# A change to a kernel

A Trainium2 kernel in raw Bass. Each change is traced through the code before it is run; then its result is given, and at the end why.

## The inputs

From the reference program:

~~~python
kernel_name = 'mk_seq_preln_d1_jaxref_r4_762ed8'
~~~

The reference program's inputs, by name, type and shape:

~~~text
L0_attn_x: float32 [8, 512, 256]
L0_attn_fWin: float32 [256, 1160]
L0_attn_fconvw: float32 [4, 1, 640]
L0_attn_fconvb: float32 [640]
L0_attn_fdtb: float32 [8]
L0_attn_fAlog: float32 [8]
L0_attn_fD: float32 [8]
L0_attn_fnormw: float32 [512]
L0_attn_fWout: float32 [512, 256]
L0_attn_bWin: float32 [256, 1160]
L0_attn_bconvw: float32 [4, 1, 640]
L0_attn_bconvb: float32 [640]
L0_attn_bdtb: float32 [8]
L0_attn_bAlog: float32 [8]
L0_attn_bD: float32 [8]
L0_attn_bnormw: float32 [512]
L0_attn_bWout: float32 [512, 256]
L0_attn_Wo: float32 [512, 256]
L0_attn_bo: float32 [256]
L0_ffn_W: float32 [256, 256]
L0_ffn_b: float32 [256]
L0_ffn_V_r: float32 [256, 32]
L0_ffn_C: float32 [256, 32]
~~~

## The kernel

This version passes the check below. Parts that the changes do not touch are left out, as marked.

~~~python
from contextlib import ExitStack
import concourse.bass as bass
from concourse import mybir
F32 = mybir.dt.float32
F32R = mybir.dt.float32r
ALU = mybir.AluOpType
ACT = mybir.ActivationFunctionType
P = 128
NB, T, D = 8, 512, 256
DI, NS, NH, HP = 512, 64, 8, 64
KW = 4
DPROJ = 2 * DI + 2 * NS + NH
Q = 128
NC = T // Q
# ... lines 15 to 20 stand in the diff
COLS = [2 * DI] + [DI + P * t for t in range(KI)] + [P * t for t in range(KI)]
NCONV = 1 + KI
NT = len(COLS)
WIN = [slice(DI, 2 * DI + 2 * NS), slice(0, DI)]
ORDER = [list(range(NC)), list(reversed(range(NC)))]
# ... lines 26 to 36 stand in the diff
        n = START.index(name)
        return n % 2, n // 2
    if phase == "loop":
        n = len(START) + LOOP.index(name)
        return n % 2, it * (len(LOOP) // 2) + n // 2
    n = len(START) + (NB - 1) * len(LOOP) + LAST.index(name)
    return n % 2, n // 2
def build(nc, x, consts, selcol, win, convw, convb, dtb, alog, dskip, normw, woutT, wo, bo, ffT, ffb, vrT, cT, out):
    with ExitStack() as ctx:
        def sb(name, shape, dt=F32):
            return ctx.enter_context(nc.sbuf_tensor(name, shape, dt))
        def sem(name):
            return ctx.enter_context(nc.semaphore(name))
        cst = sb("cst", [P, 4, P])
        ident, upto, since, ones = (cst[:, i, :] for i in range(4))
# ... lines 52 to 78 left out
        NCH = NC * NH
        v, na, e, u1, du, dd, rq, r2, r3 = (sb(n, [P, NC, 2 * NH]) for n in "v na e u1 du dd rq r2 r3".split())
        lnu, r1 = na, dd
        ss = sb("ss", [P, 2, NC])
# ... lines 83 to 92 left out
        dt_t = ot[0:4 * NH, 0:2, :].rearrange("p c n -> p (c n)")
        dt, adt, al = (sb(n, [P, 2, NC, NH]) for n in "dt adt al".split())
        s_all = sb("s_all", [P, 2, 2, NC, NH])
        wd = sb("wd", [P, 2, NCH])
        w_end = sb("w_end", [P, 2, NCH])
        e_end = sb("e_end", [P, 2, NC, KI])
        xc = sb("xc", [P, NCONV, T])
        xs = sb("xs", [P, 2, KI, T])
        bcm = sb("bcm", [P, 2, T])
# ... lines 102 to 110 stand in the diff
        hst = sb("hst", [P, NC - 1, KI, HP])
        hs = sb("hs", [P, KI, HP])
# ... lines 113 to 116 left out
        NW = DPROJ - NH
        raw_w = [[yg[:, 0].rearrange(flat)[:, 0:NW], yg[:, 1].rearrange(flat)[:, 0:NW]],
                 [xs[:, 1].rearrange(flat)[:, 0:NW], sz[:, 1].rearrange(flat)[:, 0:NW]]]
# ... lines 120 to 128 left out
        pj, py, mi = banks("pj", 3), banks("py", 2), banks("mi", 2)
        gm, = banks("gm", 1)
        tail_t, tail_f = [pj[1], pj[2], py[1], gm], [py[0], pj[0], mi[0], mi[1]]
        def ring(name, n=2):
            return [sem(f"{name}_full{i}") for i in range(n)], [sem(f"{name}_free{i}") for i in range(n)]
        pj_full, pj_free = ring("pj", 3)
        py_full, py_free = ring("py")
        mi_full, mi_free = ring("mi")
        (passed, i_loaded, c_loaded, v_loaded, f_loaded, setup_done, wdt_hi_ready, wdt_lo_ready, a_exp, x_loaded,
         ln1_stats, ln1_mv, ln1_ve, ln1_rstd, xn_ready, xnt_hi_ready, xres_ready, na_ready, e_ready, u_ready, ln_ready,
         r_ready, al_ready, wd_ready, w_ready, conv_first,
         bc_ready, xs_ready, xw_ready, m_ready, c2_ready, hs_ready, yg_ready, sq_step,
         sqsum_ready, ms_ready, rms_ready, ln2_stats, ln2_mv, ln2_ve, ln2_rstd, xn2_ready,
         otb_ready, out_stored) = (sem(n) for n in (
            "passed i_loaded c_loaded v_loaded f_loaded setup_done wdt_hi_ready wdt_lo_ready a_exp x_loaded "
            "ln1_stats ln1_mv ln1_ve ln1_rstd xn_ready xnt_hi_ready xres_ready na_ready e_ready u_ready ln_ready "
            "r_ready al_ready wd_ready w_ready conv_first bc_ready "
            "xs_ready xw_ready m_ready c2_ready hs_ready yg_ready sq_step sqsum_ready ms_ready rms_ready "
            "ln2_stats ln2_mv ln2_ve ln2_rstd xn2_ready otb_ready out_stored").split())
        last_sq = sem("last_sq")
        du_ready, dd_ready, rq_ready, r1_ready, r2_ready = (sem(n) for n in "du_ready dd_ready rq_ready r1_ready r2_ready".split())
        dt_ready, adt_ready = [sem("dt_ready_f"), sem("dt_ready_b")], [sem("adt_ready_f"), sem("adt_ready_b")]
# ... lines 151 to 156 stand in the diff
        sq_added = sem("sq_added")
        decayed, bounded = sem("decayed"), sem("bounded")
        gm_full, gm_ready = sem("gm_full"), sem("gm_ready")
        conv_step = [None, sem("conv_step1"), sem("conv_step2")]
        end_mixed, end_sums, end_ms, end_rms, end_res, end_stats, end_mv, end_var, end_rstd, end_shift = (sem(n) for n in (
            "end_mixed end_sums end_ms end_rms end_res end_stats end_mv end_var end_rstd end_shift").split())
        end_turned, end_copied, end_fed, end_bias, end_out, end_added = (sem(n) for n in (
            "end_turned end_copied end_fed end_bias end_out end_added").split())
        g_loaded = sem("g_loaded")
        x_first = [sem(f"x_first{c}") for c in range(NC)]
        r_loaded = sem("r_loaded")
        ln1_shift, ln2_shift = sem("ln1_shift"), sem("ln2_shift")
        w_loaded = [[sem(f"w_loaded_{s}{g}") for g in range(2)] for s in "fb"]
        w_hi_ready = [[sem(f"w_hi_ready_{s}{g}") for g in range(2)] for s in "fb"]
        w_lo_ready = [[sem(f"w_lo_ready_{s}{g}") for g in range(2)] for s in "fb"]
        cc_loaded = [sem("cc_loaded_f"), sem("cc_loaded_b")]
# ... lines 173 to 178 left out
        LANES = [slice(0, HP), slice(HP, P)]
        MEMBERS = [slice(0, 4, 3), slice(1, 3)]
        def alone(eng):
            eng.sem_inc(passed, 1)
        block = ctx.enter_context(nc.Block())
        @block.sync
        def _(sp):
# ... lines 186 to 223 left out
            def copy_c(b, d):
                sp.wait_ge(bc_ready, 2 * b + d + 1)
                for dst in (cc[0:NS, d, :], cc[NS:P, d, :], cz[0:NS, :]):
                    sp.dma_start(dst, bcm[NS:P, d, :]).then_inc(cc_loaded[d], 16)
            def put_rows(phase, it, b, d):
                bank, used = misc_use(phase, it, f"{d}ST")
                sp.wait_ge(mi_free[bank], used + 2)
# ... lines 231 to 236 stand in the diff
                for c in range(NC):
                    sp.dma_start(rows_dram[d, 1, :, Q * c:Q * c + Q], s_rows[NH * c:NH * c + NH, d, 1, :]).then_inc(decays_stored, 16)
            def pair_done(b, d, p):
                if not (isinstance(b, int) and b == d == 0):
                    bank, used = py_use(b - 1 + d, 1 - d, p)
                    sp.wait_ge(py_full[bank], used + 1)
                    alone(sp)
            def repeat_heads(b, d, p):
                if isinstance(b, int) and b == d == p == 0:
                    for n in range(2 * KI + 1):
                        bank, used = misc_use("start", 0, f"w{n}")
                        sp.wait_ge(mi_full[bank], used + 1)
                    bank, used = misc_use("start", 0, f"w{2 * KI}")
                    sp.wait_ge(mi_free[bank], used + 2)
# ... lines 251 to 278 left out
            def opening():
# ... lines 280 to 299 left out
                load_x("start", 0, 1)
# ... lines 301 to 306 stand in the diff
                repeat_decays(0, 0, 0)
                repeat_heads(0, 0, 2)
                repeat_heads(0, 0, 3)
                put_rows("start", 0, 0, 1)
# ... lines 311 to 316 stand in the diff
                repeat_decays(0, 1, 1)
# ... lines 318 to 323 left out
            def turn(it, more):
                if more:
                    load_x("loop", it, it + 2)
# ... lines 327 to 332 stand in the diff
                repeat_decays(it + 1, 0, 2)
                repeat_heads(it + 1, 0, 1)
                repeat_heads(it + 1, 0, 2)
                repeat_decays(it + 1, 0, 3)
                repeat_heads(it + 1, 0, 3)
                copy_c(it + 1, 1)
                put_rows("loop", it, it + 1, 1)
# ... lines 340 to 345 stand in the diff
                repeat_heads(it + 1, 1, 1)
                store("loop", it, it, 1)
                store("loop", it, it, 2)
                repeat_heads(it + 1, 1, 2)
                store("loop", it, it, 3)
                repeat_heads(it + 1, 1, 3)
                repeat_decays(it + 1, 1, 2)
                repeat_decays(it + 1, 1, 3)
            opening()
            with sp.Fori(0, NB - 2) as it:
                turn(it, True)
            turn(NB - 2, False)
            for c in range(NC):
                sp.wait_ge(end_out, c + 1)
                sp.dma_start(out[NB - 1, Q * c:Q * c + Q, :], ot[:, c, :]).then_inc(out_stored, 16)
            sp.wait_ge(out_stored, 16 * NC * NB + 1)
        @block.tensor
        def _(pe):
            def misc(phase, it, name):
                bank, used = misc_use(phase, it, name)
                pe.wait_ge(mi_free[bank], used + 1)
                return mi[bank], mi_full[bank]
            def fold(n):
                if n == 0:
                    pe.wait_ge(g_loaded, 16 * 6)
                ps, full = misc("start", 0, f"w{n}")
                if n < 2 * KI:
                    d, t = divmod(n, KI)
                    for m in range(KD):
                        mm = pe.matmul(ps[:, 0:D], raw_woutT[:, 2 * d + m, P * t:P * t + P], raw_wo[:, 2 * d + m, :],
                                       start=(m == 0), stop=(m == KD - 1))
                else:
                    for k in range(KD):
                        mm = pe.matmul(ps[:, D * k:D * k + D], raw_vrT[:, P * k:P * k + P], raw_cT, start=True, stop=True)
                mm.then_inc(full, 1)
            def norm_transposed(phase, it, b):
                pe.wait_ge(xn_ready, NC * b + NC)
                for k in range(KD):
                    ps, full = misc(phase, it, f"a{k}")
# ... lines 385 to 387 left out
            def released(phase, it, name):
                bank, used = misc_use(phase, it, name)
                pe.wait_ge(mi_free[bank], used + 2)
# ... lines 391 to 394 left out
            def three_passes(ps, hi, lo):
                for k in range(KD):
                    pe.matmul(ps[:], hi(k), xnt_hi[:, k, :], start=(k == 0), stop=False)
                    pe.matmul(ps[:], hi(k), xnt_lo[:, k, :], start=False, stop=False)
                    mm = pe.matmul(ps[:], lo(k), xnt_hi[:, k, :], start=False, stop=(k == KD - 1))
# ... lines 400 to 408 left out
            def dt_project(phase, it):
                if phase == "start":
                    pe.wait_ge(wdt_lo_ready, 1)
                ps, full = misc(phase, it, "dtm")
                for k in range(KD):
                    pe.matmul(ps[:], wdt_both[:, k, :], xnt_hi[:, k, :], start=(k == 0), stop=False)
                    mm = pe.matmul(ps[:], wdt_both[:, k, :], xnt_lo[:, k, :], start=False, stop=(k == KD - 1))
                mm.then_inc(full, 1)
            def dt_transposed(phase, it):
                released(phase, it, "dtm")
                alone(pe)
                ps, full = misc(phase, it, "dtt")
                alone(pe)
                for c in range(NC):
                    mm = pe.transpose(ps[:, 4 * NH * c:4 * NH * (c + 1)], dt_t[:, Q * c:Q * c + Q], ident[0:4 * NH, 0:4 * NH])
                mm.then_inc(full, 1)
            def sums(phase, it, b, d):
                pe.wait_ge(al_ready, 2 * b + d + 1)
                ps, full = misc(phase, it, f"{d}S")
                av = al[:, d].rearrange("p c h -> p (c h)")
                pe.matmul(ps[:, 0:NCH], tri[d], av, start=True, stop=True)
                pe.matmul(ps[:, NCH:2 * NCH], ones, av, start=True, stop=True).then_inc(full, 1)
            def s_transposed(phase, it, b, d):
                released(phase, it, f"{d}S")
# ... lines 433 to 452 stand in the diff
                for c in range(NC):
                    mm = pe.matmul(gm[:, Q * c:Q * c + Q], bcm[:, d, Q * c:Q * c + Q], cz[:, Q * c:Q * c + Q],
                                   start=True, stop=True)
# ... lines 456 to 479 stand in the diff
                pairs = (2 * two, 2 * two + 1)
                bank = [py_use(b, d, p)[0] for p in pairs]
                if two == 0:
                    released(phase, it, f"{d}s{NC - 2}")
                pe.wait_ge(c2_ready, 2 + KI * u + 2 * two + 2)
                alone(pe)
                for j in range(NC - 1):
                    c = ORDER[d][j + 1]
                    chunk = slice(Q * c, Q * c + Q)
                    for swap in range(2):
                        for half in range(2):
                            rows, to = LANES[half], LANES[half ^ swap]
                            mm = pe.matmul(py[bank[swap]][to, chunk], hst[rows, j, pairs[swap], :], es[rows, pairs[swap], chunk],
                                           start=False, stop=(j == NC - 2), skip_group_check=True)
                        if j == NC - 2:
                            mm.then_inc(py_full[bank[swap]], 1)
            def squares(phase, it, b, d):
                pe.wait_ge(sqsum_ready, 2 * b + d + 1)
                ps, full = misc(phase, it, f"{d}ss")
                for c in range(NC):
                    mm = pe.transpose(ps[:, Q * c:Q * c + Q], sqsum[:, Q * c:Q * c + Q], ident)
                mm.then_inc(full, 1)
            def mix(phase, it, b, d, c):
                half, i = divmod(c, 2)
                if c == 0:
                    pe.wait_ge(yg_ready, KI * (2 * b + d + 1))
                if i == 0:
                    ps, full = misc(phase, it, f"{d}o{half}")
                else:
                    bank, _ = misc_use(phase, it, f"{d}o{half}")
                    ps, full = mi[bank], mi_full[bank]
                for t in range(KI):
                    mm = pe.matmul(ps[:, D * i:D * i + D], yg[:, d, t, Q * c:Q * c + Q], wc[:, d, t, :],
# ... lines 513 to 527 left out
            def last_sums(b, t):
# ... lines 529 to 534 left out
                for c in range(NC):
                    mm = pe.matmul(pj[bank][:, c:c + 1], last_squares[:, t, Q * c:Q * c + Q], ones[:, 0:1],
# ... lines 537 to 547 left out
            def last_transposed(b, c):
                pe.wait_ge(xn2_ready, NC * b + c + 1)
                for k in range(KD):
                    mm = pe.transpose(tail_t[c][:, P * k:P * k + P], xn2[:, c, P * k:P * k + P], ident)
                mm.then_inc(end_turned, 1)
            def last_feed(c):
# ... lines 554 to 556 left out
                for k in range(KD):
                    mm = pe.matmul(tail_f[c][:, 0:D], xn2t[:, c % 2, k, :], wff[:, k, :], start=(k == 0), stop=(k == KD - 1))
                mm.then_inc(end_fed, 1)
            def norm2_transposed(phase, it, b, c):
                pe.wait_ge(xn2_ready, NC * b + c + 1)
                ps, full = misc(phase, it, f"t{c}")
                for k in range(KD):
                    mm = pe.transpose(ps[:, P * k:P * k + P], xn2[:, c, P * k:P * k + P], ident)
                mm.then_inc(full, 1)
            def feed(phase, it, c):
                released(phase, it, f"t{c}")
                ps, full = misc(phase, it, f"f{c}")
                for k in range(KD):
                    mm = pe.matmul(ps[:, 0:D], xn2t[:, c % 2, k, :], wff[:, k, :], start=(k == 0), stop=(k == KD - 1))
                mm.then_inc(full, 1)
# ... lines 572 to 582 stand in the diff
                wait_xnt(phase, it)
# ... lines 584 to 608 left out
            def first_scan():
# ... lines 610 to 626 stand in the diff
                project(b, 1, 4)
# ... lines 628 to 634 left out
                inter(phase, it, b, 0, 1)
# ... lines 636 to 648 stand in the diff
                mix(phase, it, b, 0, 1)
# ... lines 650 to 672 left out
                last_feed(2)
# ... lines 674 to 686 stand in the diff
                squares(phase, it, last, 1)
# ... lines 688 to 749 left out
        def _(act):
            def misc(phase, it, name):
                bank, used = misc_use(phase, it, name)
                act.wait_ge(mi_full[bank], used + 1)
                return mi[bank], mi_free[bank]
# ... lines 755 to 809 left out
            def decay_w(b, d):
                act.wait_ge(wd_ready, 2 * b + d + 1)
                nc.scalar.activation(w_end[:, d], wd[:, d], ACT.Exp).then_inc(w_ready, 1)
            def decay_e(b, d):
                for half in range(2):
                    ends = s_all[LANES[half], d, 1].rearrange("p c (s z) -> p c s z", z=4)[:, :, :, MEMBERS[half]]
                    i = nc.scalar.activation(e_end[LANES[half], d].rearrange("p c (s z) -> p c s z", z=2), ends, ACT.Exp)
                i.then_inc(end_ready, 1)
            def bound(b, d, h):
# ... lines 819 to 822 left out
                for c in range(NC):
                    o = c * NH + h
                    i = nc.scalar.activation(bs[:, h, Q * c:Q * c + Q], bs[:, h, Q * c:Q * c + Q], ACT.Relu,
                                             bias=s_all[:, d, 0, c, h:h + 1], scale=-1.0)
                i.then_inc(bounded, 1)
# ... lines 828 to 837 stand in the diff
                                     scale=rstd1[:, c:c + 1]).then_inc(xn_ready, 1)
# ... lines 839 to 842 left out
            def norm2(phase, it, c):
                ps, free = misc(phase, it, f"t{c}")
                nc.scalar.activation(xn2t[:, c % 2], ps[:, 0:D].rearrange("p (k n) -> p k n", k=KD), ACT.Copy).then_inc(free, 1)
# ... lines 846 to 852 left out
            def last_copy(c):
# ... lines 854 to 856 left out
                nc.scalar.activation(xn2t[:, c % 2], tail_t[c][:, 0:D].rearrange("p (k n) -> p k n", k=KD),
                                     ACT.Copy).then_inc(end_copied, 1)
# ... lines 859 to 861 left out
            def gates(b, d, *tiles):
                for t in tiles:
# ... lines 864 to 870 stand in the diff
                norm_high(phase, it, 0)
# ... lines 872 to 906 left out
            def first_scan():
                phase, it, b = "start", 0, 0
                gate(b, 0, NT - 1)
# ... lines 910 to 916 stand in the diff
                bound(b, 0, 2)
# ... lines 918 to 947 left out
            def last_scan():
                phase, it, b = "last", 0, NB - 1
                bound(b, 1, 0)
# ... lines 951 to 957 stand in the diff
                decay(b, 1, 2)
# ... lines 959 to 980 left out
                last_copy(3)
# ... lines 982 to 988 stand in the diff
                bound(b, 0, 0)
# ... lines 990 to 1085 left out
        def _(dve):
# ... lines 1087 to 1091 left out
            def misc(phase, it, name):
                bank, used = misc_use(phase, it, name)
                dve.wait_ge(mi_full[bank], used + 1)
                return mi[bank], mi_free[bank]
# ... lines 1096 to 1170 left out
            def s_copy(phase, it, d):
                ps, free = misc(phase, it, f"{d}S")
                dve.tensor_copy(s_all[:, d].rearrange("p s c h -> p (s c h)"), ps[:, 0:2 * NCH]).then_inc(free, 1)
            def s_copied(phase, it, d):
                bank, used = misc_use(phase, it, f"{d}S")
                dve.wait_ge(mi_free[bank], used + 2)
# ... lines 1177 to 1180 left out
            def conv(b, d, t, s):
# ... lines 1182 to 1189 left out
                i = dve.scalar_tensor_tensor(xc[:, t, to], pj[bank][:, of], cw[:, d, t, KW - 1 - s:KW - s],
                                             xc[:, t, to], ALU.mult, ALU.add)
                i.then_inc(pj_free[bank] if s == KW - 1 else conv_step[s], 1)
# ... lines 1193 to 1203 stand in the diff
                dve.tensor_tensor(own, own, tri[d].unsqueeze(1).broadcast_to([P, NC, Q]), ALU.mult).then_inc(gm_ready, 1)
            def weights(phase, it, b, d, h):
# ... lines 1206 to 1208 left out
                dve.wait_ge(decayed, NH * u + h + 1)
                dve.tensor_tensor(bs[:, h, :], bs[:, h, :], gm[:], ALU.mult).then_inc(m_ready, 1)
            def state(phase, it, b, d, j):
                u = 2 * b + d
                ps, free = misc(phase, it, f"{d}s{j}")
# ... lines 1214 to 1216 left out
                if j == 0:
                    dve.tensor_copy(hst[:, j], view).then_inc(free, 1)
                else:
                    dve.tensor_tensor(hst[:, j], view, hs[:], ALU.add).then_inc(free, 1)
# ... lines 1221 to 1232 left out
            def squares(phase, it, d):
                ps, free = misc(phase, it, f"{d}ss")
                dve.tensor_reduce(ss[:, d, :], ps[:].rearrange("p (c n) -> p c n", c=NC), mybir.AxisListType.X, ALU.add).then_inc(free, 1)
            def mix(phase, it, b, d, c):
                half, i = divmod(c, 2)
                ps, free = misc(phase, it, f"{d}o{half}")
# ... lines 1239 to 1241 left out
                mm = dve.scalar_tensor_tensor(xres[:, c, :], ps[:, D * i:D * i + D], rms[:, d, c:c + 1], xres[:, c, :],
                                              ALU.mult, ALU.add)
                mm.then_inc(free if i else res_step, 1)
            def norm2_bn(phase, it, b, c):
                half, i = divmod(c, 2)
# ... lines 1247 to 1256 left out
            def feed(phase, it, b, c):
                ps, free = misc(phase, it, f"f{c}")
# ... lines 1259 to 1265 left out
            def last_residual(b, c):
                half, i = divmod(c, 2)
                bank, _ = misc_use("last", 0, f"1o{half}")
                dve.wait_ge(end_mixed, half + 1)
                dve.wait_ge(end_rms, 1)
                dve.scalar_tensor_tensor(xres[:, c, :], mi[bank][:, D * i:D * i + D], rms[:, 1, c:c + 1], xres[:, c, :],
                                         ALU.mult, ALU.add).then_inc(end_res, 1)
# ... lines 1273 to 1278 left out
            def last_norm(half):
                two = slice(2 * half, 2 * half + 2)
                dve.wait_ge(end_mv, 2 * half + 2)
                dve.tensor_scalar(negm2[:, two], mv2[:, two, 0], -1.0, None, ALU.mult)
                dve.tensor_scalar(ve2[:, two], mv2[:, two, 1], 1.0, EPS, ALU.mult, ALU.add).then_inc(end_var, 1)
            def last_add(c):
# ... lines 1285 to 1299 stand in the diff
                scores(b, 1)
# ... lines 1301 to 1344 left out
                conv(nxt, 0, 4, 3)
# ... lines 1346 to 1361 stand in the diff
                conv(b, 1, 0, 2)
# ... lines 1363 to 1366 left out
                conv(b, 1, 1, 1)
# ... lines 1368 to 1376 stand in the diff
                state(phase, it, b, 0, 1)
# ... lines 1378 to 1394 left out
                conv(b, 1, 4, 2)
# ... lines 1396 to 1408 stand in the diff
                squares(phase, it, 0)
# ... lines 1410 to 1448 left out
            def forward_scan(phase, it, b, last):
                more = phase == "loop"
                ahead = not (isinstance(b, int) and b == NB - 1)
# ... lines 1452 to 1461 stand in the diff
                state(phase, it, b, 0, 0)
# ... lines 1463 to 1518 left out
                s_rest(phase, it, 1)
# ... lines 1520 to 1525 stand in the diff
                norm1_bn(0, 2)
# ... lines 1527 to 1569 left out
                conv(0, 0, 4, 3)
# ... lines 1571 to 1576 stand in the diff
            first_scan()
# ... lines 1578 to 1584 left out
        def _(pool):
            def keep_x(b):
                pool.wait_ge(r_loaded, 16 * (b + 1))
                pool.tensor_tensor(xres[:], xres[:], bo_sb[:].unsqueeze(1).broadcast_to([P, NC, D]), ALU.add).then_inc(xres_ready, 1)
            def padded(src, mid, scale, mid_ready):
                alone(pool)
                pool.tensor_scalar(mid, src, scale, EPS, ALU.mult, ALU.add).then_inc(mid_ready, 1)
# ... lines 1592 to 1603 left out
            def norm1_shift(b):
                pool.wait_ge(ln1_rstd, b + 1)
                pool.tensor_tensor(shift1[:], negm1[:], rstd1[:], ALU.mult).then_inc(ln1_shift, 1)
# ... lines 1607 to 1609 left out
            def norm2_neg(b):
                pool.wait_ge(ln2_mv, NC * (b + 1))
                alone(pool)
                pool.tensor_scalar(negm2[:], mv2[:, :, 0], -1.0, None, ALU.mult)
            def norm2_root(b):
                root(ve2[:], rstd2[:], ln2_ve, ln2_rstd, b)
            def norm2_shift(b):
                pool.wait_ge(ln2_rstd, b + 1)
                pool.tensor_tensor(shift2[:], negm2[:], rstd2[:], ALU.mult).then_inc(ln2_shift, 1)
            def mean_square(phase, it, d):
                bank, used = misc_use(phase, it, f"{d}ss")
                pool.wait_ge(mi_free[bank], used + 2)
# ... lines 1622 to 1637 stand in the diff
            def decayed_state(phase, it, b, d, j):
                if j == 1:
                    pool.wait_ge(end_ready, 2 * b + d + 1)
                bank, used = misc_use(phase, it, f"{d}s{j - 1}")
                pool.wait_ge(mi_free[bank], used + 2)
                pool.tensor_tensor(hs[:], hst[:, j - 1], e_end[:, d, ORDER[d][j], :].unsqueeze(2).broadcast_to([P, KI, HP]),
                                   ALU.mult).then_inc(hs_ready, 1)
            def gate(b, d, p):
                bank, used = py_use(b, d, p)
                pool.wait_ge(py_free[bank], used + 2)
                pool.tensor_tensor(yg[:, d, p, :], yg[:, d, p, :], sz[:, d, p, :], ALU.mult).then_inc(yg_ready, 1)
# ... lines 1649 to 1674 left out
            def last_root(half):
                two = slice(2 * half, 2 * half + 2)
                pool.wait_ge(end_var, half + 1)
                pool.tensor_tensor(rstd2[:, two], ve2[:, two], halves[:, two], ALU.pow).then_inc(end_rstd, 1)
            def last_shift(half):
                two = slice(2 * half, 2 * half + 2)
                pool.wait_ge(end_rstd, half + 1)
                pool.tensor_tensor(shift2[:, two], negm2[:, two], rstd2[:, two], ALU.mult).then_inc(end_shift, 1)
            def last_bias(b, half):
                two = slice(2 * half, 2 * half + 2)
                if half == 0:
                    pool.wait_ge(out_stored, 16 * NC * b + 1)
                pool.wait_ge(end_var, half + 1)
                pool.tensor_tensor(ot[:, two], xres[:, two], ffb_sb[:].unsqueeze(1).broadcast_to([P, 2, D]), ALU.add).then_inc(end_bias, 1)
            def result_bias(phase, it, b):
                bank, used = misc_use(phase, it, "1o1")
                pool.wait_ge(mi_free[bank], used + 2)
                pool.wait_ge(out_stored, 16 * NC * b + 1)
# ... lines 1693 to 1704 stand in the diff
                decayed_c(b, 1, 1)
# ... lines 1706 to 1717 left out
                square(phase, it, b, 1, 3)
# ... lines 1719 to 1729 stand in the diff
                decayed_c(b, 0, 1)
# ... lines 1731 to 1742 left out
                square(phase, it, b, 0, 2)
# ... lines 1744 to 1758 stand in the diff
                decayed_c(b, 1, 3)
# ... lines 1760 to 1767 left out
                last_bias(b, 1)
# ... lines 1769 to 1779 stand in the diff
                rms_root(last, 1)
# ... lines 1781 to 1822 left out
    tok = np.arange(P)
# ... lines 1824 to 1860 left out
~~~

## The check

Each version is built for the chip and then run in the instruction-level simulator with its race detector on. The run must end, and the outputs must be finite and agree with the reference within bounds. A version can fail by a data race, a semaphore race, a deadlock, NaN or inf, wrong values, a read of memory that it has not written, or a refusal by the build. The simulator fills memory that was never written with NaN and refuses most reads of bytes that still belong to an earlier tile.

## Change 1, to the kernel above

~~~diff
--- before.py
+++ after.py
@@ -15,6 +15,8 @@
 KD = D // P
 KI = DI // P
 RANK = 32
+SQ = 32
+BLK = P // SQ
 EPS = 1e-5
 A_FLOOR = -88.0
 PIECES = 3
@@ -26,11 +28,11 @@
 LATER = [slice(Q, T), slice(0, T - Q)]
 FFN = ["t0", "t1", "f0", "f1", "t2", "t3", "f2", "f3"]
 START = (["a0", "a1", "dtm", "dtt", "w0", "w1", "w2", "w3", "w4", "0S", "w5", "0ST", "w6", "w7", "w8"]
-         + ["0x0", "0bt", "0x1", "0s0", "1S", "1ST", "0x2", "0x3", "0s1", "0s2"])
-LOOP = ["1bt", "1x0", "1x1", "1x2", "1x3", "a0", "a1", "1s0", "1s1", "dtm", "0ss", "dtt", "0o0", "1s2",
-        "0o1", "0S", "0ST", "0bt", "0x0", "0x1", "0x2", "0x3", "0s0", "1ss", "0s1", "0s2", "1o0", "1o1",
+         + ["0s0", "1S", "1ST", "0s1", "0s2"])
+LOOP = ["a0", "a1", "1s0", "1s1", "dtm", "0ss", "dtt", "0o0", "1s2",
+        "0o1", "0S", "0ST", "0s0", "1ss", "0s1", "0s2", "1o0", "1o1",
         "1S", "1ST", "t0", "t1", "f0", "f1", "t2", "t3", "f2", "f3"]
-LAST = ["1x0", "1x1", "1x2", "1bt", "1x3", "1s0", "0o0", "0ss", "1s1", "0o1", "1s2", "1o0", "1o1"]
+LAST = ["1s0", "0o0", "0ss", "1s1", "0o1", "1s2", "1o0", "1o1"]
 assert len(LOOP) % 2 == 0
 def misc_use(phase, it, name):
     if phase == "start":
@@ -102,9 +104,9 @@
         cc = sb("cc", [P, 2, T])
         cz = sb("cz", [P, T])
         sz = sb("sz", [P, 2, KI, T])
-        xdt = sb("xdt", [P, NC, DI])
-        xw = sb("xw", [P, NC - 1, DI])
-        btok = sb("btok", [P, NC, NS])
+        turned = sb("turned", [P, BLK, NC, SQ * (1 + KI)])
+        xw = turned[:].rearrange("p b c r -> p (b c r)")[:, 0:(NC - 1) * DI].rearrange("p (j n) -> p j n", j=NC - 1)
+        tok = sb("tok", [P, NC, P, 1 + KI])
         s_rows = sb("s_rows", [NCH, 2, 2, Q])
         bs = sb("bs", [P, NH, T])
         es = sb("es", [P, KI, T])
@@ -151,6 +153,8 @@
         res_step = sem("res_step")
         end_ready = sem("end_ready")
         rows_stored, decays_ready, decays_stored = sem("rows_stored"), sem("decays_ready"), sem("decays_stored")
+        turn_ready, step_ready = sem("turn_ready"), sem("step_ready")
+        tok_loaded = [sem(f"tok_loaded{i}") for i in range(BLK)]
         bs_loaded = [sem(f"bs_loaded{p}") for p in range(KI)]
         es_loaded = [sem(f"es_loaded{p}") for p in range(KI)]
         rows_dram = nc.dram_tensor("rows_dram", (2, 2, NH, T), F32, kind="Internal").ap()
@@ -231,6 +235,13 @@
                 alone(sp)
                 for c in range(NC):
                     sp.dma_start(rows_dram[d, 0, :, Q * c:Q * c + Q], s_rows[NH * c:NH * c + NH, d, 0, :]).then_inc(rows_stored, 16)
+            def carry(b, d):
+                sp.wait_ge(turn_ready, (1 + KI) * (2 * b + d + 1))
+                pair_done(b, d, KI - 1)
+                for i in range(BLK):
+                    for q in range(BLK):
+                        sp.dma_start(tok[SQ * q:SQ * q + SQ, :, SQ * i:SQ * i + SQ, :].rearrange("p c r t -> p c (r t)"),
+                                     turned[SQ * i:SQ * i + SQ, q]).then_inc(tok_loaded[i], 16)
             def put_decays(b, d):
                 sp.wait_ge(decays_ready, 2 * b + d + 1)
                 alone(sp)
@@ -301,6 +312,7 @@
                 load_residual0()
                 put_rows("start", 0, 0, 0)
                 copy_c(0, 0)
+                carry(0, 0)
                 repeat_heads(0, 0, 0)
                 put_decays(0, 0)
                 repeat_heads(0, 0, 1)
@@ -311,6 +323,7 @@
                 repeat_decays(0, 0, 1)
                 repeat_decays(0, 0, 2)
                 repeat_decays(0, 0, 3)
+                carry(0, 1)
                 repeat_heads(0, 1, 0)
                 put_decays(0, 1)
                 repeat_decays(0, 1, 0)
@@ -327,6 +340,7 @@
                 copy_c(it + 1, 0)
                 put_rows("loop", it, it + 1, 0)
                 put_decays(it + 1, 0)
+                carry(it + 1, 0)
                 repeat_heads(it + 1, 0, 0)
                 repeat_decays(it + 1, 0, 0)
                 repeat_decays(it + 1, 0, 1)
@@ -340,6 +354,7 @@
                 load_residual(it + 1)
                 put_decays(it + 1, 1)
                 store("loop", it, it, 0)
+                carry(it + 1, 1)
                 repeat_heads(it + 1, 1, 0)
                 repeat_decays(it + 1, 1, 0)
                 repeat_decays(it + 1, 1, 1)
@@ -433,20 +448,6 @@
                 ps, full = misc(phase, it, f"{d}ST")
                 alone(pe)
                 pe.transpose(ps[0:2 * NCH, 0:Q], s_all[:, d].rearrange("p s c h -> p (s c h)"), ident).then_inc(full, 1)
-            def b_tokens(phase, it, b, d):
-                pe.wait_ge(bc_ready, 2 * b + d + 1)
-                ps, full = misc(phase, it, f"{d}bt")
-                for c in range(NC):
-                    mm = pe.transpose(ps[:, P * c:P * c + P], bcm[:, d, Q * c:Q * c + Q], ident)
-                mm.then_inc(full, 1)
-            def x_tokens(phase, it, b, d, j):
-                if j == 0:
-                    pe.wait_ge(xs_ready, KI * (2 * b + d + 1))
-                ps, full = misc(phase, it, f"{d}x{j}")
-                c = ORDER[d][j]
-                for t in range(KI):
-                    mm = pe.transpose(ps[:, P * t:P * t + P], xs[:, d, t, Q * c:Q * c + Q], ident)
-                mm.then_inc(full, 1)
             def scores(phase, it, b, d):
                 pe.wait_ge(cc_loaded[d], 48 * (b + 1))
                 pe.wait_ge(m_ready, 2 + NH * (2 * b + d))
@@ -456,24 +457,24 @@
                 mm.then_inc(gm_full, 1)
             def state(phase, it, b, d, j):
                 u = 2 * b + d
-                if j == 0:
-                    released(phase, it, f"{d}bt")
                 pe.wait_ge(xw_ready, (NC - 1) * u + j + 1)
                 ps, full = misc(phase, it, f"{d}s{j}")
                 heads = xw[:, j, :].rearrange("p (s z q) -> p s z q", z=4, q=HP)
                 for half in range(2):
                     mm = pe.matmul(ps[LANES[half], 0:DI // 2].rearrange("p (s z q) -> p s z q", z=2, q=HP),
-                                   btok[:, ORDER[d][j], :], heads[:, :, MEMBERS[half], :], start=True, stop=True, skip_group_check=True)
+                                   tok[:, ORDER[d][j], 0:NS, KI], heads[:, :, MEMBERS[half], :], start=True, stop=True, skip_group_check=True)
                 mm.then_inc(full, 1)
             def intra(b, d, p):
                 u = 2 * b + d
                 bank, used = py_use(b, d, p)
                 pe.wait_ge(py_free[bank], used + 1)
                 pe.wait_ge(m_ready, 2 + NH * u + 2 * p + 2)
+                if p == 0:
+                    pe.wait_ge(step_ready, NC * (u + 1))
                 for c in range(NC):
                     for half in range(2):
                         h = 2 * p + half
-                        pe.matmul(py[bank][HP * half:HP * half + HP, Q * c:Q * c + Q], xdt[:, c, HP * h:HP * h + HP],
+                        pe.matmul(py[bank][HP * half:HP * half + HP, Q * c:Q * c + Q], tok[:, c, HP * half:HP * half + HP, p],
                                   bs[:, h, Q * c:Q * c + Q], start=(c == 0), stop=False, skip_group_check=True)
             def inter(phase, it, b, d, two):
                 u = 2 * b + d
@@ -572,11 +573,6 @@
             def reversed_scan(phase, it, b, nxt):
                 more = phase == "loop"
                 project(b, 1, NT - 1)
-                b_tokens(phase, it, b, 1)
-                x_tokens(phase, it, b, 1, 0)
-                x_tokens(phase, it, b, 1, 1)
-                x_tokens(phase, it, b, 1, 2)
-                x_tokens(phase, it, b, 1, 3)
                 norm_transposed(phase, it, nxt)
                 scores(phase, it, b, 1)
                 state(phase, it, b, 1, 0)
@@ -610,17 +606,12 @@
                 phase, it, b = "start", 0, 0
                 project(b, 0, NT - 1)
                 project(b, 1, 0)
-                x_tokens(phase, it, b, 0, 0)
-                b_tokens(phase, it, b, 0)
                 project(b, 1, 1)
-                x_tokens(phase, it, b, 0, 1)
                 state(phase, it, b, 0, 0)
                 scores(phase, it, b, 0)
                 sums(phase, it, b, 1)
                 project(b, 1, 2)
                 s_transposed(phase, it, b, 1)
-                x_tokens(phase, it, b, 0, 2)
-                x_tokens(phase, it, b, 0, 3)
                 project(b, 1, 3)
                 state(phase, it, b, 0, 1)
                 state(phase, it, b, 0, 2)
@@ -636,13 +627,8 @@
                 project(b, 1, 7)
             def last_scan():
                 phase, it, b = "last", 0, NB - 1
-                x_tokens(phase, it, b, 1, 0)
-                x_tokens(phase, it, b, 1, 1)
                 scores(phase, it, b, 1)
-                x_tokens(phase, it, b, 1, 2)
                 project(b, 1, NT - 1)
-                b_tokens(phase, it, b, 1)
-                x_tokens(phase, it, b, 1, 3)
                 state(phase, it, b, 1, 0)
                 mix(phase, it, b, 0, 0)
                 squares(phase, it, b, 0)
@@ -674,13 +660,8 @@
                 last_feed(3)
             def forward_scan(phase, it, b, last):
                 more = phase == "loop"
-                b_tokens(phase, it, b, 0)
                 project(b, 0, NT - 1)
-                x_tokens(phase, it, b, 0, 0)
-                x_tokens(phase, it, b, 0, 1)
                 project(b, 1, 0)
-                x_tokens(phase, it, b, 0, 2)
-                x_tokens(phase, it, b, 0, 3)
                 scores(phase, it, b, 0)
                 project(b, 1, 1)
                 state(phase, it, b, 0, 0)
@@ -828,10 +809,6 @@
             def decay(b, d, h):
                 act.wait_ge(bounded, NH * (2 * b + d) + h + 1)
                 nc.scalar.activation(bs[:, h, :], bs[:, h, :], ACT.Exp, scale=-1.0).then_inc(decayed, 1)
-            def b_tokens(phase, it, d):
-                ps, free = misc(phase, it, f"{d}bt")
-                src = ps[:].rearrange("p (c n) -> p c n", c=NC)[:, :, 0:NS]
-                nc.scalar.activation(btok[:], src, ACT.Copy).then_inc(free, 1)
             def norm1_scale(b, c):
                 act.wait_ge(ln1_shift, b + 1)
                 nc.scalar.activation(xin[:, c, :], xin[:, c, :], ACT.Identity, bias=shift1[:, c:c + 1],
@@ -864,7 +841,6 @@
                     gate(b, d, t)
             def reversed_scan(phase, it, b, nxt):
                 more = phase == "loop"
-                b_tokens(phase, it, 1)
                 gate(b, 1, NT - 1)
                 decay_w(b, 1)
                 bound(b, 1, 0)
@@ -910,7 +886,6 @@
                 decay_w(b, 0)
                 conv_start(b, 1, 0)
                 decay_e(b, 0)
-                b_tokens(phase, it, 0)
                 bound(b, 0, 0)
                 conv_start(b, 1, 1)
                 bound(b, 0, 1)
@@ -951,7 +926,6 @@
                 decay_w(b, 1)
                 decay_e(b, 1)
                 bound(b, 1, 1)
-                b_tokens(phase, it, 1)
                 decay(b, 1, 0)
                 decay(b, 1, 1)
                 bound(b, 1, 2)
@@ -982,7 +956,6 @@
             def forward_scan(phase, it, b):
                 more = phase == "loop"
                 ahead = not (isinstance(b, int) and b == NB - 1)
-                b_tokens(phase, it, 0)
                 gate(b, 0, NT - 1)
                 decay_w(b, 0)
                 conv_start(b, 1, 0)
@@ -1193,11 +1166,24 @@
             def convs(b, d, t):
                 for s in range(1, KW):
                     conv(b, d, t, s)
-            def x_tokens(phase, it, d, j):
-                ps, free = misc(phase, it, f"{d}x{j}")
+            def turn(b, d, t):
+                u = 2 * b + d
+                if t < KI:
+                    dve.wait_ge(xs_ready, KI * u + t + 1)
+                else:
+                    dve.wait_ge(bc_ready, u + 1)
+                dve.transpose(turned[:].rearrange("p b c (r t) -> p c b r t", t=1 + KI)[:, :, :, :, t],
+                              xs[:, d, t, :] if t < KI else bcm[:, d, :]).then_inc(turn_ready, 1)
+            def step(b, d, j):
+                if j == 0:
+                    for i in range(BLK):
+                        dve.wait_ge(tok_loaded[i], 16 * BLK * (2 * b + d + 1))
+                    dve.wait_ge(dt_ready[d], b + 1)
                 c = ORDER[d][j]
-                dve.tensor_tensor(xdt[:, c, :].rearrange("p (h q) -> p h q", h=NH), ps[:].rearrange("p (h q) -> p h q", h=NH),
-                                  dt[:, d, c, :].unsqueeze(2).broadcast_to([P, NH, HP]), ALU.mult).then_inc(free, 1)
+                own = tok[:, c, :, 0:KI].rearrange("p (z q) t -> p z t q", z=2)
+                i = dve.tensor_tensor(own, own, dt[:, d, c, :].rearrange("p (t z) -> p z t", z=2).unsqueeze(3).broadcast_to([P, 2, KI, HP]),
+                                        ALU.mult)
+                i.then_inc(step_ready, 1)
             def scores(b, d):
                 own = gm[:].rearrange("p (c q) -> p c q", c=NC)
                 dve.wait_ge(gm_full, 2 * b + d + 1)
@@ -1285,15 +1271,12 @@
                 dve.wait_ge(end_fed, c + 1)
                 dve.wait_ge(end_bias, c // 2 + 1)
                 dve.tensor_tensor(ot[:, c, :], tail_f[c][:, 0:D], ot[:, c, :], ALU.add).then_inc(end_out, 1)
-            def tokens(phase, it, d, *chunks):
-                for j in chunks:
-                    x_tokens(phase, it, d, j)
             def reversed_scan(phase, it, b, nxt):
                 more = phase == "loop"
-                x_tokens(phase, it, 1, 0)
-                x_tokens(phase, it, 1, 1)
-                x_tokens(phase, it, 1, 2)
-                x_tokens(phase, it, 1, 3)
+                step(b, 1, 0)
+                step(b, 1, 1)
+                step(b, 1, 2)
+                step(b, 1, 3)
                 norm_low(phase, it, nxt, 0)
                 norm_low(phase, it, nxt, 1)
                 state(phase, it, b, 1, 0)
@@ -1346,16 +1329,21 @@
                 outputs(b, 1, 2)
                 outputs(b, 1, 3)
                 s_rest(phase, it, 0)
+                turn(nxt, 0, 4)
+                turn(nxt, 0, 0)
+                turn(nxt, 0, 1)
+                turn(nxt, 0, 2)
+                turn(nxt, 0, 3)
             def first_scan():
                 phase, it, b = "start", 0, 0
                 norm1_bn(b + 1, 0)
                 norm1_bn(b + 1, 1)
-                x_tokens(phase, it, 0, 0)
+                step(b, 0, 0)
                 norm1_bn(b + 1, 2)
                 conv(b, 1, 0, 1)
                 dt_value(b, 1)
                 dt_decay(b, 1)
-                x_tokens(phase, it, 0, 1)
+                step(b, 0, 1)
                 state(phase, it, b, 0, 0)
                 dt_floor(b, 1)
                 norm1_bn(b + 1, 3)
@@ -1368,9 +1356,9 @@
                 norm1_aggr(b + 1, 2)
                 scores(b, 0)
                 conv(b, 1, 1, 2)
-                x_tokens(phase, it, 0, 3)
+                step(b, 0, 3)
                 norm1_aggr(b + 1, 3)
-                x_tokens(phase, it, 0, 2)
+                step(b, 0, 2)
                 conv(b, 1, 1, 3)
                 conv(b, 1, 2, 1)
                 conv(b, 1, 3, 1)
@@ -1396,13 +1384,18 @@
                 conv(b, 1, 4, 3)
                 outputs(b, 0, 2)
                 outputs(b, 0, 3)
+                turn(b, 1, 4)
+                turn(b, 1, 0)
+                turn(b, 1, 1)
+                turn(b, 1, 2)
+                turn(b, 1, 3)
             def last_scan():
                 phase, it, b = "last", 0, NB - 1
-                x_tokens(phase, it, 1, 0)
-                x_tokens(phase, it, 1, 1)
+                step(b, 1, 0)
+                step(b, 1, 1)
                 scores(b, 1)
-                x_tokens(phase, it, 1, 2)
-                x_tokens(phase, it, 1, 3)
+                step(b, 1, 2)
+                step(b, 1, 3)
                 weights(phase, it, b, 1, 0)
                 state(phase, it, b, 1, 0)
                 weights(phase, it, b, 1, 1)
@@ -1452,10 +1445,10 @@
                 if ahead:
                     norm1_bn(b + 1, 0)
                     norm1_bn(b + 1, 1)
-                x_tokens(phase, it, 0, 0)
-                x_tokens(phase, it, 0, 1)
-                x_tokens(phase, it, 0, 2)
-                x_tokens(phase, it, 0, 3)
+                step(b, 0, 0)
+                step(b, 0, 1)
+                step(b, 0, 2)
+                step(b, 0, 3)
                 dt_value(b, 1)
                 scores(b, 0)
                 weights(phase, it, b, 0, 0)
@@ -1520,6 +1513,11 @@
                 outputs(b, 0, 3)
                 feed(phase, it, last, 2)
                 feed(phase, it, last, 3)
+                turn(b, 1, 4)
+                turn(b, 1, 0)
+                turn(b, 1, 1)
+                turn(b, 1, 2)
+                turn(b, 1, 3)
             def opening():
                 norm1_bn(0, 0)
                 norm1_bn(0, 1)
@@ -1571,6 +1569,11 @@
                 fold_ffn()
                 split_low(1, 1, 0)
                 split_low(1, 1, 1)
+                turn(0, 0, 4)
+                turn(0, 0, 0)
+                turn(0, 0, 1)
+                turn(0, 0, 2)
+                turn(0, 0, 3)
             setup()
             opening()
             dve.wait_ge(f_loaded, 16 * 8)
@@ -1622,16 +1625,15 @@
                 padded(ss[:, d, :], ms[:, d, :], 1.0 / DI, ms_ready)
             def rms_root(b, d):
                 root(ms[:, d, :], rms[:, d, :], ms_ready, rms_ready, 2 * b + d)
-            def decayed_x(phase, it, b, d, j):
+            def decayed_x(b, d, j):
                 if j == 0:
                     pool.wait_ge(w_ready, 2 * b + d + 1)
-                bank, used = misc_use(phase, it, f"{d}x{j}")
-                pool.wait_ge(mi_free[bank], used + 2)
+                pool.wait_ge(step_ready, NC * (2 * b + d) + j + 1)
                 c = ORDER[d][j]
-                o = c * NH
-                hq = "p (h q) -> p h q"
-                pool.tensor_tensor(xw[:, j, :].rearrange(hq, h=NH), xdt[:, c, :].rearrange(hq, h=NH),
-                                   w_end[:, d, o:o + NH].unsqueeze(2).broadcast_to([P, NH, HP]), ALU.mult).then_inc(xw_ready, 1)
+                ends = w_end[:, d, c * NH:c * NH + NH].rearrange("p (t z) -> p z t", z=2).unsqueeze(3).broadcast_to([P, 2, KI, HP])
+                i = pool.tensor_tensor(xw[:, j, :].rearrange("p (t z q) -> p z t q", t=KI, z=2),
+                                       tok[:, c, :, 0:KI].rearrange("p (z q) t -> p z t q", z=2), ends, ALU.mult)
+                i.then_inc(xw_ready, 1)
             def decayed_c(b, d, p):
                 pool.wait_ge(es_loaded[p], 32 * (2 * b + d + 1))
                 pool.tensor_tensor(es[:, p, LATER[d]], cc[:, d, LATER[d]], es[:, p, LATER[d]], ALU.mult).then_inc(c2_ready, 1)
@@ -1693,12 +1695,12 @@
                 pool.tensor_tensor(ot[:], xres[:], ffb_sb[:].unsqueeze(1).broadcast_to([P, NC, D]), ALU.add).then_inc(otb_ready, 1)
             def reversed_scan(phase, it, b, nxt):
                 more = phase == "loop"
-                decayed_x(phase, it, b, 1, 0)
-                decayed_x(phase, it, b, 1, 1)
+                decayed_x(b, 1, 0)
+                decayed_x(b, 1, 1)
                 square(phase, it, b, 0, 3)
                 decayed_state(phase, it, b, 1, 1)
                 add_square(b, 0, 3)
-                decayed_x(phase, it, b, 1, 2)
+                decayed_x(b, 1, 2)
                 decayed_c(b, 1, 0)
                 mean_square(phase, it, 0)
                 decayed_state(phase, it, b, 1, 2)
@@ -1719,11 +1721,11 @@
                 add_square(b, 1, 3)
             def first_scan():
                 phase, it, b = "start", 0, 0
-                decayed_x(phase, it, b, 0, 0)
+                decayed_x(b, 0, 0)
                 decayed_state(phase, it, b, 0, 1)
-                decayed_x(phase, it, b, 0, 1)
+                decayed_x(b, 0, 1)
                 norm1_neg(b + 1)
-                decayed_x(phase, it, b, 0, 2)
+                decayed_x(b, 0, 2)
                 norm1_var(b + 1)
                 decayed_state(phase, it, b, 0, 2)
                 decayed_c(b, 0, 0)
@@ -1744,15 +1746,15 @@
                 add_square(b, 0, 2)
             def last_scan():
                 phase, it, b = "last", 0, NB - 1
-                decayed_x(phase, it, b, 1, 0)
+                decayed_x(b, 1, 0)
                 square(phase, it, b, 0, 3)
                 add_square(b, 0, 3)
-                decayed_x(phase, it, b, 1, 1)
+                decayed_x(b, 1, 1)
                 decayed_state(phase, it, b, 1, 1)
                 mean_square(phase, it, 0)
                 rms_root(b, 0)
                 decayed_c(b, 1, 0)
-                decayed_x(phase, it, b, 1, 2)
+                decayed_x(b, 1, 2)
                 decayed_state(phase, it, b, 1, 2)
                 decayed_c(b, 1, 1)
                 decayed_c(b, 1, 2)
@@ -1769,11 +1771,11 @@
             def forward_scan(phase, it, b, last):
                 more = phase == "loop"
                 ahead = not (isinstance(b, int) and b == NB - 1)
-                decayed_x(phase, it, b, 0, 0)
-                decayed_x(phase, it, b, 0, 1)
+                decayed_x(b, 0, 0)
+                decayed_x(b, 0, 1)
                 decayed_c(b, 0, 0)
                 decayed_state(phase, it, b, 0, 1)
-                decayed_x(phase, it, b, 0, 2)
+                decayed_x(b, 0, 2)
                 decayed_state(phase, it, b, 0, 2)
                 decayed_c(b, 0, 1)
                 mean_square(phase, it, 1)
~~~

### Trace

1. Hunks in order.
   - Constants: `SQ = 32`, `BLK = 4`.
   - Ring lists: the `x*` and `bt` names leave `START`, `LOOP` and `LAST`.
   - Buffers: `xdt`, `xw` and `btok` go; `turned` [P,4,4,160] and `tok` [P,4,128,5] come; `xw` becomes a view of `turned`.
   - Semaphores: `turn_ready`, `step_ready`, `tok_loaded[0..3]`.
   - SP: `carry`, called once per (b, d).
   - PE: `b_tokens` and `x_tokens` removed; `state` and `intra` read `tok`.
   - ACT: `b_tokens` removed.
   - DVE: `turn` and `step` replace `x_tokens`.
   - Pool: `decayed_x` waits on `step_ready` and reads `tok`.

2. Ring lists. `START` has 15 + 5 = 20 names, `LOOP` 9 + 9 + 10 = 28, `LAST` 8. `assert len(LOOP) % 2 == 0` holds, and each loop trip advances each bank by 14 uses. The printed PE order in `first_scan` is 0s0, then `sums` 1S, `s_transposed` 1ST, 0s1, 0s2, which matches the list. `last_scan` prints 1s0, 0o0, 0ss, also matching. Nothing wrong here.

3. Space. Removed: 8192 + 6144 + 1024 = 15360 B per partition. Added: 10240 + 10240 = 20480 B. Growth is 5120 B, and the total cannot be formed because other allocations are left out.

4. Does the data land in the right place? `turn` transposes 32×32 blocks, the block form the Trainium skill gives for the VectorE transpose. The output view runs over c, q, r, so `turned[32i+a, q, c, r, t]` = channel 32i+r at token 128c+32q+a. `carry` writes `tok[32q+a, c, 32i+r, t]` from it. Both DMA sides are [32, 4, 160], with partitions in dim 0 only. `tok` therefore holds token on the partition, then chunk, channel within the tile, and tile. The mapping is right. The output has three free dims (c, q, r) and the input is flat with 512 elements; the counts are equal. Whether the builder asks for equal shapes is not shown, and this stays a small risk.

5. Heads. `step` uses z over 64-channel halves and t over tiles, and `dt` as `(t z)`, giving h = 2t + z. `intra` takes `tok[:, c, HP * half:..., p]` with h = 2p + half, so they agree. `state` takes `tok[:, ..., 0:NS, KI]`, the B half of `bcm`, which `step` never scales. `decayed_x` writes `xw` as `(t z q)`, so channel 128t+64z+q is kept. Each elementwise operand has three free dims, which fits the three 3-D patterns of tensor_tensor, and all are in SBUF, so Pool is legal.

6. Can `carry` overwrite `tok` while the previous unit uses it? `pair_done(b, d, KI - 1)` waits for `py_full` of the previous unit's pair 3. That increment sits on a matmul issued after `intra` and `state`, and the Trainium skill (TensorE) says MATMULs complete in program order. Pool's reads of `tok` precede `xw_ready`, which PE waited on. Closed by `sp.wait_ge(py_full[bank], used + 1)`.

7. Does the `xw` alias clash with `turned`? Pool writes `xw` after `step_ready`. The first `step` waits `tok_loaded[i]` ≥ 64(u+1) for every i, and four DMAs of 16 give exactly 64 per unit, so all reads of `turned` have ended. The next `turn` on DVE follows the DVE `state` calls, which wait `mi_full` of the matmuls that read `xw`. The alias is ordered both ways.

8. Does `carry` deadlock SP? `carry(0, 0)` needs five `turn_ready`, issued at the end of the DVE opening. `carry(it+1, 0)` needs unit (it, 1) pair 3, whose `repeat_heads` and `repeat_decays` were issued in the preceding turn. `carry(it+1, 1)` needs unit (it+1, 0) pair 3, whose repeats stand above it in the same turn; its turns follow `feed(..., 3)`, which needs no store that comes after `carry`. No cycle appears in the printed lines; the ACT producers of `xs_ready` are partly left out.

9. Do the counts on `step_ready` name the chunk that is read? Pool: `pool.wait_ge(step_ready, NC * (2 * b + d) + j + 1)`, then it reads `tok[:, c, :, 0:KI]` with `c = ORDER[d][j]`. DVE: `i.then_inc(step_ready, 1)` after each `step`, in call order. In `reversed_scan`, `forward_scan` and `last_scan` the calls run j = 0, 1, 2, 3, so count 4u+3 means j = 2 is done (for u = 1: 7; for the last unit u = 15: 63).

10. `first_scan` on DVE has another order: `step(b, 0, 0)`, `step(b, 0, 1)`, later `step(b, 0, 3)`, `norm1_aggr(b + 1, 3)`, `step(b, 0, 2)`. With u = 0 the count is 1 after chunk 0, 2 after chunk 1, 3 after chunk 3, and 4 only after chunk 2. No other step call can hide in the unchanged left-out lines, since `step` is a new name.

11. What does Pool do at count 3? `decayed_x(b, 0, 2)` waits `step_ready` ≥ 0 + 2 + 1 = 3 and then reads `tok[:, 2, :, 0:KI]`. The third increment came from chunk 3, while `step(b, 0, 2)` still has to rewrite chunk 2 in place (`own` is both output and input). The old code waited on `mi_free[bank]` with `used + 2` of the exact use `0x2`, a count tied to that bank's own chunk; the single counter loses that tie.

12. Does another wait restore the order? `w_ready` is waited for only at j = 0. Pool's calls before `decayed_x(b, 0, 2)` are `decayed_x(b, 0, 1)` and `norm1_neg(b + 1)`. The body of `norm1_neg` is left out; if it waits for the last `norm1_aggr` of batch 1, that instruction stands before `step(b, 0, 2)` and so cannot cover it. `es`, `hst` and `w_end` say nothing of chunk 2. Nothing printed orders the Pool read after the DVE write. If the wait is on that last aggregate, Pool is released just as DVE reaches the 512-element step, so the two are close in time.

13. The remaining users of the counter. `intra` at p = 0 waits `NC * (u + 1)` = 4, so PE sees every chunk scaled. `state` j = 2 waits on `xw_ready` 3, which Pool may give with an unscaled or half-scaled chunk 2, so the carried state of batch 0 forward would also be wrong. `step` j = 0 is called first everywhere, so its `tok_loaded` and `dt_ready` waits cover the rest.

14. Weighing. The copies, the alias and the ring lists hold. The fault is in the first scan: Pool's read of chunk 2 of `tok` and DVE's in-place multiply of it share no order, whatever the timing. The race detector should report it before any output is compared. Wrong values would be the later consequence. A build refusal over space or the transpose operand shapes remains a lesser possibility. The forecast is a data race on `tok` between `step(b, 0, 2)` and `decayed_x(b, 0, 2)`.

Verdict before the run: it fails with a data race (chance of passing: 4 in 100).

### Result

The version failed with a data race.

~~~text
RaceCondition: Single-core race (core 0)
READ(tok) without proper synchronization with prior op WRITE(tok) which is DVE instruction #82, but this READ is only synchronized with DVE instructions through #81.
Prior Instruction I-3092 : DVE TensorTensor out=[dt.float32@tok_set+1280:[[2560, 128], [320, 2], [1, 4], [5, 64]]] in=[dt.float32@tok_set+1280:[[2560, 128], [320, 2], [1, 4], [5, 64]], dt.float32@dt_set+16:[[64, 128], [1, 2], [2, 4], [0, 64]]] op=AluOpType.mult  update:S[step_ready]++1
Current Instruction I-4025 :  PL TensorTensor wait:S[step_ready]>=3 out=[dt.float32@turned_set+1024:[[2560, 128], [64, 2], [128, 4], [1, 64]]] in=[dt.float32@tok_set+1280:[[2560, 128], [320, 2], [1, 4], [5, 64]], dt.float32@w_end_set+16:[[64, 128], [1, 2], [2, 4], [0, 64]]] op=AluOpType.mult  update:S[xw_ready]++1
~~~

## Trying a fix

Steps 10 to 12 found this fault: DVE #82 is `step(b, 0, 2)` (`tok_set+1280`, chunk 2), and Pool I-4025 waits only for `step_ready` ≥ 3, covered through #81. The repair can make the third increment chunk 2's; swapping the two calls restores the order every other scan has.

~~~diff
--- before.py
+++ after.py
@@ -1357,7 +1357,7 @@
                 scores(b, 0)
                 conv(b, 1, 1, 2)
+                step(b, 0, 2)
+                norm1_aggr(b + 1, 3)
                 step(b, 0, 3)
-                norm1_aggr(b + 1, 3)
-                step(b, 0, 2)
                 conv(b, 1, 1, 3)
                 conv(b, 1, 2, 1)
~~~

With the calls in order 0, 1, 2, 3, count 3 follows the write of chunk 2, and `intra` still waits for 4. The swapped calls carry no waits, as those stand at j = 0 only, so no new deadlock or count appears. The race stopped the run early, so a later fault, for instance between a `turn` read of `xs` or `bcm` and its next writer in left-out lines, could still show. A pass is the likelier result. Chance of passing: 80 in 100.

The patched version passed the check.

The run confirms that count 3 now covers the chunk that `decayed_x(b, 0, 2)` reads and that no later fault shows in the check; the patched version was not run on a chip. The swap cures the fault and adds no wait. It gives up no part of the change: chunk 3 is only scaled later, and the wait for its count is `intra`'s, for all four. The other scan bodies already call `step` in order.

## Why change 1 failed

`step_ready` is one counter: its values carry no chunk number. With no other wait that orders the pair, a wait for `NC * (2 * b + d) + j + 1` is right for chunk `ORDER[d][j]` only if that chunk's increment is among the unit's first j + 1. Pool's three waits together therefore need the order j = 0, 1, 2. The rule comes from the code and the message.

Before the change `0x2` and `0x3` stood in adjacent places of `START`, hence in different banks, so the order 3 before 2 was harmless. A chip could be harmed too: the Trainium skill (Trainium Architecture — The Big Picture) says the engines run in parallel and synchronise only through semaphores.

The trace in hindsight. The forecast was right, and by the real cause. Steps 10 and 11 decided it.

Step 12's list of Pool's calls before `decayed_x(b, 0, 2)` is incomplete: it leaves out `decayed_x(b, 0, 0)` and `decayed_state(phase, it, b, 0, 1)`. The latter waits for `end_ready`, which ACT raises in `decay_e`, and for the bank of `0s0`, which DVE frees in a `state` call before `step(b, 0, 2)`, so the conclusion stands.

Step 12 also rested on the left-out body of `norm1_neg`. The message fits its guess that Pool is ordered up to the last `norm1_aggr`, but does not name that instruction: likely only. Step 4's doubt about the transpose shapes and step 3's open space total are settled for the build, since the program was built and simulated. Step 8's claim of no cycle rested partly on left-out ACT lines; the patched version ran to its end. Its words "the preceding turn" do not hold for `it = 0`: the repeats of unit (0, 1) belong to `opening`, where some are printed and the rest must stand in left-out lines. Step 13's consequence for the carried state was not observed, since the race was reported first.

To carry over. When waits on per-use semaphores are merged into one counter that several pieces of a buffer share, list the producer's calls in every scan body and check that the increment of the piece the consumer reads at count n is among the first n, or that another wait orders that read after the write.
